# A change to a kernel

A Trainium2 kernel in Tile for eight cores. Each change is traced through the code before it is run; then its result is given, and at the end why.

## The reference

~~~python
import numpy as np
import jax
import jax.numpy as jnp
def _softmax(x, axis=-1):
    return jax.nn.softmax(x, axis=axis)
def _gelu(x):
    return jax.nn.gelu(x, approximate=True)
def _silu(x):
    return jax.nn.silu(x)
def _sigmoid(x):
    return jax.nn.sigmoid(x)
def _layernorm(x, axis=-1, eps=1e-05):
    m = jnp.mean(x, axis=axis, keepdims=True)
    v = jnp.var(x, axis=axis, keepdims=True)
    return (x - m) / jnp.sqrt(v + eps)
def _scatter_add(tgt, idx, src, axis=0):
    return tgt.at[idx].add(src)
def _segment_sum(src, seg, n):
    return jax.ops.segment_sum(src, seg, n)
kernel_name = 'mk_seq_postln_d1_jaxref_r4_a902ff'
def setup_float32(seed: int=0):
    np.random.seed(seed)
    _w = jnp.asarray
    def _L0_attn_setup():
        import jax, jax.numpy as jnp
        import numpy as np
        DIM = 256
        N_HEADS = 16
        HEAD_DIM = DIM // N_HEADS
        SCALE = HEAD_DIM ** (-0.5)
        key = jax.random.key(0)
        k1, k2, k3 = jax.random.split(key, 3)
        x = jax.random.normal(k1, (4, 512, DIM), dtype=jnp.float32)
        w_qkv = jax.random.normal(k2, (DIM, 3 * DIM), dtype=jnp.float32) * DIM ** (-0.5)
        w_proj = jax.random.normal(k3, (DIM, DIM), dtype=jnp.float32) * DIM ** (-0.5)
        b_proj = jnp.zeros((DIM,), dtype=jnp.float32)
        return {'x': x, 'w_qkv': w_qkv, 'w_proj': w_proj, 'b_proj': b_proj}
    _L0_attn_in = _L0_attn_setup()
    def _L0_ffn_setup():
        import jax, jax.numpy as jnp
        import numpy as np
        B, C, D = (2, 512, 256)
        I = 512
        E, K = (8, 2)
        CF = 1.25
        key = jax.random.key(0)
        k1, k2, k3, k4 = jax.random.split(key, 4)
        scale = 0.02
        return {'hidden_states': jax.random.normal(k1, (B, C, D), jnp.float32), 'Wg': jax.random.normal(k2, (E, D), jnp.float32) * scale, 'W1': jax.random.normal(k3, (E, D, 2 * I), jnp.float32) * scale, 'W2': jax.random.normal(k4, (E, I, D), jnp.float32) * scale}
    _L0_ffn_in = _L0_ffn_setup()
    _d = {'L0_attn_x': _L0_attn_in['x'], 'L0_attn_w_qkv': _L0_attn_in['w_qkv'], 'L0_attn_w_proj': _L0_attn_in['w_proj'], 'L0_attn_b_proj': _L0_attn_in['b_proj'], 'L0_ffn_Wg': _L0_ffn_in['Wg'], 'L0_ffn_W1': _L0_ffn_in['W1'], 'L0_ffn_W2': _L0_ffn_in['W2']}
    _x0 = _d['L0_attn_x']
    _d['L0_attn_x'] = jax.random.normal(jax.random.fold_in(jax.random.key(0), 1), (32, 512, 256), dtype=_x0.dtype)
    del _x0
    return _d
def reference_float32(L0_attn_x, L0_attn_w_qkv, L0_attn_w_proj, L0_attn_b_proj, L0_ffn_Wg, L0_ffn_W1, L0_ffn_W2):
    def _L0_attn_ref(x, w_qkv, w_proj, b_proj):
        import jax, jax.numpy as jnp
        import numpy as np
        DIM = 256
        N_HEADS = 16
        HEAD_DIM = DIM // N_HEADS
        SCALE = HEAD_DIM ** (-0.5)
        b, s, d = x.shape
        qkv = (x @ w_qkv).reshape(b, s, 3, N_HEADS, HEAD_DIM)
        q, k, v = jnp.moveaxis(qkv, 2, 0)
        scores = jnp.einsum('bqhd,bkhd->bhqk', q, k) * SCALE
        attn = jax.nn.softmax(scores, axis=-1)
        out = jnp.einsum('bhqk,bkhd->bqhd', attn, v).reshape(b, s, d)
        return out @ w_proj + b_proj
    def _L0_ffn_ref(hidden_states, Wg, W1, W2):
        import jax, jax.numpy as jnp
        import numpy as np
        B, C, D = (2, 512, 256)
        I = 512
        E, K = (8, 2)
        CF = 1.25
        Bx, Cx, d = hidden_states.shape
        N = Bx * Cx
        cap = int(N * K * CF / E)
        x = hidden_states.reshape(N, d)
        logits = x @ Wg.T
        top_v, top_i = jax.lax.top_k(logits, K)
        gates = jax.nn.softmax(top_v, axis=-1)
        flat_e = top_i.reshape(N * K)
        gates_f = gates.reshape(N * K)
        tok = jnp.repeat(jnp.arange(N), K)
        onehot = jax.nn.one_hot(flat_e, E, dtype=jnp.int32)
        pos = jnp.cumsum(onehot, axis=0) - 1
        pos_f = jnp.take_along_axis(pos, flat_e[:, None], axis=1)[:, 0]
        keep = pos_f < cap
        pos_safe = jnp.where(keep, pos_f, cap)
        exp_batches = jnp.zeros((E, cap, d), x.dtype).at[flat_e, pos_safe].set(x[tok], mode='drop')
        h = jnp.einsum('ecd,edf->ecf', exp_batches, W1)
        inp, gate = jnp.split(h, 2, axis=-1)
        h = jax.nn.gelu(inp, approximate=False) * gate
        exp_out = jnp.einsum('eci,eid->ecd', h, W2)
        gathered = exp_out[flat_e, jnp.minimum(pos_safe, cap - 1)]
        contrib = jnp.where(keep, gates_f, 0.0)[:, None] * gathered
        out = jax.ops.segment_sum(contrib, tok, num_segments=N)
        return out.reshape(Bx, Cx, d)
    x = L0_attn_x
    x = _layernorm(x + _L0_attn_ref(x, L0_attn_w_qkv, L0_attn_w_proj, L0_attn_b_proj), axis=-1)
    x = _layernorm(x + _L0_ffn_ref(x, L0_ffn_Wg, L0_ffn_W1, L0_ffn_W2), axis=-1)
    return x
_drawn_inputs = setup_float32
def setup_float32(seed=0):
    import zlib
    import numpy as np
    out = dict(_drawn_inputs(seed))
    spreads = {'L0_attn_b_proj': (0.0, 0.1)}
    factors = {'L0_ffn_Wg': 3.652, 'L0_ffn_W1': 3.188, 'L0_ffn_W2': 3.181}
    for name, (base, spread) in spreads.items():
        noise = np.random.default_rng([zlib.crc32(name.encode()), seed]).standard_normal(out[name].shape)
        drawn = base * np.exp(spread * noise) if base else spread * noise
        out[name] = jnp.asarray(drawn.astype(out[name].dtype))
    for name, factor in factors.items():
        out[name] = (out[name] * factor).astype(out[name].dtype)
    return out
def setup_inputs():
    return {k: jnp.asarray(v).astype(jnp.bfloat16) for k, v in setup_float32(0).items()}
def reference(**inputs):
    out = reference_float32(**{k: v.astype(jnp.float32) for k, v in inputs.items()})
    return jax.tree.map(lambda v: v.astype(jnp.bfloat16), out)
~~~

## The kernel

This version passes the check below.

~~~python
from concourse import mybir, bass
from concourse.bass import IndirectOffsetOnAxis
from concourse.ap import dram_disjoint_views
BF = mybir.dt.bfloat16
F32 = mybir.dt.float32
I32 = mybir.dt.int32
U32 = mybir.dt.uint32
AF = mybir.ActivationFunctionType
ALU = mybir.AluOpType
AX = mybir.AxisListType
ET = mybir.EngineType
EPS = 1e-5
NB = 4
NT = 16
NU = 2
UB = NB // NU
UT = NT // NU
R = 512 * UB
NJ = 2 * UT + 7
CAP = 5120
DEN_LO = 1e-24
DEN_HI = 1e33
HP = 400
NOSYNC = mybir.DependencyInfo(mybir.DependencyClass.NoSync, mybir.DependencyReason.DATA)
WHY = "the value is clamped or a count where it is made"
def input_shard_spec():
    return {"L0_attn_x": (("core_a", "core_b", "hbm"), None, None)}
def kernel(tc, ins, outs):
    nc = tc.nc
    x_d = ins["L0_attn_x"]
    wqkv_d = ins["L0_attn_w_qkv"]
    wp_d = ins["L0_attn_w_proj"]
    bp_d = ins["L0_attn_b_proj"]
    wg_d = ins["L0_ffn_Wg"]
    w1_d = ins["L0_ffn_W1"]
    w2_d = ins["L0_ffn_W2"]
    out = outs[0]
    from contextlib import ExitStack
    st = ExitStack()
    cp = st.enter_context(tc.sbuf_pool(name="const", bufs=1))
    ps = st.enter_context(tc.tile_pool(name="ps", bufs=1, space=bass.MemoryType.PSUM))
    dr = st.enter_context(tc.tile_pool(name="dr", bufs=1, space=bass.MemoryType.DRAM))
    def pm(shape, dt=F32):
        return ps.tile(shape, dt, tag="m", bufs=3, name="m")
    V, G, S, P = nc.vector, nc.gpsimd, nc.scalar, nc.tensor
    x_sb = [cp.tile([128, 4, 256], BF, name=f"x_sb{b}") for b in range(NB)]
    def load_x(b):
        nc.sync.dma_start(out=x_sb[b][:], in_=x_d[b].rearrange("(t p) d -> p t d", p=128))
    load_x(0)
    wq_raw = cp.tile([128, 2, 768], BF, name="wq_raw")
    nc.scalar.dma_start(out=wq_raw[:], in_=wqkv_d.rearrange("(c p) f -> p c f", p=128))
    for b in range(1, NB):
        load_x(b)
    wp_pad = cp.tile([128, 4, 264], BF, name="wp_pad")
    G.memset(wp_pad[:], 0.0)
    wp_v = wp_d.rearrange("(m q a p r) d -> p q r m a d", m=2, q=2, a=2, p=2)
    wg_raw = cp.tile([8, 256], BF, name="wg_raw")
    brow = cp.tile([1, 264], BF, name="brow")
    bT = cp.tile([128, 2], BF, name="bT")
    for j in range(4):
        for m in range(2):
            nc.scalar.dma_start(out=wp_pad[32 * j:32 * j + 16, 2 * m:2 * m + 2, 0:256], in_=wp_v[j // 2][j % 2][:, m])
    nc.scalar.dma_start(out=wg_raw[:], in_=wg_d[:, :])
    nc.scalar.dma_start(out=brow[:, 0:256], in_=bp_d[:].unsqueeze(0))
    nc.scalar.dma_start(out=bT[:], in_=bp_d.rearrange("(c p) -> p c", p=128))
    ident = cp.tile([128, 128], BF, name="ident")
    G.memset(ident[:], 0.0)
    G.affine_select(out=ident[:], in_=ident[:], compare_op=ALU.not_equal, fill=1.0, base=0,
                    pattern=[[-1, 128]], channel_multiplier=1)
    hrow = cp.tile([128, 4], F32, name="hrow")
    for a in range(4):
        V.tensor_reduce(hrow[:, a:a + 1], ident[:].rearrange("p (j a r) -> p j a r", a=4, r=16)[:, :, a, :],
                        axis=AX.XY, op=ALU.add)
    v_aug = [cp.tile([128, 4, 16, 32], BF, name=f"v_aug{b}") for b in range(2)]
    for b in range(2):
        G.memset(v_aug[b][:], 1.0)
    upper = cp.tile([128, 128], BF, name="upper")
    G.memset(upper[:], 0.0)
    G.affine_select(out=upper[:], in_=upper[:], compare_op=ALU.is_ge, fill=1.0, base=0,
                    pattern=[[-1, 128]], channel_multiplier=1)
    ones = cp.tile([128, 128], BF, name="ones")
    V.memset(ones[:], 1.0)
    it = cp.tile([128, 8], I32, name="it")
    G.iota(it[:], pattern=[[-1, 8]], base=8, channel_multiplier=0)
    w8 = cp.tile([128, 8], F32, name="w8")
    V.tensor_copy(w8[:], it[:])
    er = cp.tile([128, 8], F32, name="er")
    V.tensor_scalar(er[:], w8[:], -float(R), 8.0 * R, op0=ALU.mult, op1=ALU.add)
    itj = cp.tile([1, NJ], I32, name="itj")
    G.iota(itj[:], pattern=[[1, NJ]], base=0, channel_multiplier=0)
    jt = cp.tile([1, NJ], F32, name="jt")
    V.tensor_copy(jt[:], itj[:])
    itr = cp.tile([128, 8, 8], I32, name="itr")
    G.iota(itr[:], pattern=[[1, 8], [-1, 8]], base=0, channel_multiplier=0)
    tri = cp.tile([128, 8, 8], F32, name="tri")
    V.tensor_scalar(tri[:], itr[:], 0.0, None, op0=ALU.is_gt)
    negh = cp.tile([128, NT], F32, name="negh")
    V.memset(negh[:], -0.5)
    reset = cp.tile([128, 8, 4], F32, name="reset")
    V.memset(reset[:], 1.0)
    V.memset(reset[:, :, 0:1], 0.0)
    zero8 = cp.tile([128, 8], F32, name="zero8")
    V.memset(zero8[:], 0.0)
    zero = cp.tile([128, 256], BF, name="zero")
    V.memset(zero[:], 0.0)
    x1 = cp.tile([128, NT, 256], BF, name="x1")
    mv = cp.tile([128, NT, 2], F32, name="mv")
    rstd = cp.tile([128, NT], F32, name="rstd")
    lraw = cp.tile([128, NT, 8], F32, name="lraw")
    den = cp.tile([128, 16, 16], F32, name="den")
    oh = [cp.tile([128, NT, 8], F32, name=f"oh{k}") for k in range(2)]
    pos = cp.tile([128, NT, 8], F32, name="pos")
    gt = [cp.tile([128, NT], F32, name=f"gt{k}") for k in range(2)]
    cnt = [cp.tile([128, 8], F32, name=f"cnt{b}") for b in range(NB)]
    tb = [cp.tile([128, 8], F32, name=f"tb{u}") for u in range(NU)]
    wreg = [cp.tile([1, NJ], I32, name=f"wreg{u}") for u in range(NU)]
    rreg = [cp.tile([1, NJ], I32, name=f"rreg{u}") for u in range(NU)]
    hs = cp.tile([128, NJ, 2, 512], BF, name="hs")
    wall = cp.tile([128, 8, 3072], BF, name="wall")
    wallf = wall[:].rearrange("p e f -> p (e f)")
    xs_d = [dr.tile([8 * R, 256], BF, name=f"xs_d{u}") for u in range(NU)]
    ys_d = [dr.tile([NJ * 128, 256], BF, name=f"ys_d{u}") for u in range(NU)]
    yviews = [dram_disjoint_views(ys_d[u], NJ) for u in range(NU)]
    iw = cp.tile([128, 2, 264], BF, name="iw")
    swg = cp.tile([128, 8], F32, name="swg")
    def setup_proj():
        G.memset(iw[:], 0.0)
        for c in range(2):
            V.tensor_copy(iw[:, c, 128 * c:128 * c + 128], ident[:])
            t = pm([128, 8], BF)
            P.transpose(t[:], wg_raw[:, 128 * c:128 * c + 128], ident[0:8, 0:8])
            V.tensor_copy(iw[:, c, 256:264], t[:])
        for g in range(4):
            t = pm([128, 2, 128], BF)
            for c in range(2):
                P.transpose(t[:, c, :], wp_pad[:, g, 128 * c:128 * c + 128], ident[:])
            wpT = ap.tile([128, 2, 128], BF, name="wpT", bufs=2)
            V.tensor_copy(wpT[:], t[:])
            t2 = pm([128, 8])
            for c in range(2):
                P.matmul(t2[:], lhsT=wpT[:, c, :], rhs=iw[:, c, 256:264], start=c == 0, stop=c == 1)
            V.tensor_copy(wp_pad[:, g, 256:264], t2[:])
        t = pm([1, 8])
        for c in range(2):
            P.matmul(t[:], lhsT=bT[:, c:c + 1], rhs=iw[:, c, 256:264], start=c == 0, stop=c == 1)
        V.tensor_copy(brow[:, 256:264], t[:])
        t = pm([128, 8])
        for c in range(2):
            P.matmul(t[:], lhsT=ones[:], rhs=iw[:, c, 256:264], start=c == 0, stop=c == 1)
        V.tensor_copy(swg[:], t[:])
    def load_expert(e):
        nc.sync.dma_start(out=wall[:, e, 0:2048].rearrange("p (c f) -> p c f", c=2),
                          in_=w1_d[e].rearrange("(c p) f -> p c f", p=128))
        nc.sync.dma_start(out=wall[:, e, 2048:3072].rearrange("p (c d) -> p c d", c=4),
                          in_=w2_d[e].rearrange("(c p) d -> p c d", p=128))
    def clear_xs(u, e):
        nc.sync.dma_start(out=xs_d[u][R * e:R * e + R, :].rearrange("(t p) d -> p t d", p=128),
                          in_=zero[:].unsqueeze(1).to_broadcast([128, R // 128, 256]))
    T = {}
    def prep_items(b, guard=False):
        def xt():
            xT = ap.tile([128, 2, 512], BF, name="xT", bufs=3)
            T["xT", b] = xT
            for c in range(2):
                t = pm([128, 512], BF)
                for k in range(4):
                    P.transpose(t[:, 128 * k:128 * k + 128], x_sb[b][:, k, 128 * c:128 * c + 128], ident[:])
                V.tensor_copy(xT[:, c, :], t[:])
        def v(k):
            xT = T["xT", b]
            t = pm([128, 2, 256])
            for s in range(2):
                for c in range(2):
                    P.matmul(t[:, s, :], lhsT=xT[:, c, 128 * (k + s):128 * (k + s) + 128], rhs=wq_raw[:, c, 512:768],
                             start=c == 0, stop=c == 1)
            V.tensor_copy(v_aug[b % 2][:, k:k + 2, :, 0:16], t[:].rearrange("p s (h r) -> p s h r", r=16))
        def q(m):
            if m == 0:
                T["q", b] = ap.tile([128, 2, 512], BF, name="q", bufs=2)
            t = pm([128, 512])
            for c in range(2):
                P.matmul(t[:], lhsT=wq_raw[:, c, 128 * m:128 * m + 128], rhs=T["xT", b][:, c, :], start=c == 0, stop=c == 1)
            V.tensor_copy(T["q", b][:, m, :], t[:])
        def k(m):
            if m == 0:
                T["k", b] = ap.tile([128, 8, 512], BF, name="k", bufs=2)
            t = pm([128, 512])
            for c in range(2):
                P.matmul(t[:], lhsT=wq_raw[:, c, 256 + 128 * m:384 + 128 * m], rhs=T["xT", b][:, c, :], start=c == 0, stop=c == 1)
            kf = ap.tile([128, 512], BF, name="kf", bufs=2)
            V.tensor_copy(kf[:], t[:])
            for a in range(4):
                V.tensor_scalar(T["k", b][:, 4 * m + a, :], kf[:], hrow[:, a:a + 1], None, op0=ALU.mult)
        vs = [lambda: v(0), lambda: v(2)]
        if guard:
            return [xt] + vs + [lambda: prep_guard(b)]
        return [xt, lambda: q(0), lambda: k(0), lambda: v(0), lambda: v(2), lambda: q(1), lambda: k(1)]
    def prep_guard(b):
        xT = T["xT", b]
        indcol = ap.tile([128, 1], F32, name="indcol")
        V.tensor_reduce(indcol[:], ident[:].rearrange("p (j r) -> p j r", r=32)[:, :, 16], axis=AX.X, op=ALU.add)
        pads = []
        for i in range(2):
            dst = ap.tile([128, 8, 512], BF, name="k", bufs=2)
            for g in range(4):
                m, a = g // 2, g % 2
                w = ap.tile([128, 2, 4, 32], BF, name="wpad", bufs=1)
                V.memset(w[:], 0.0)
                for c in range(2):
                    for j in range(4):
                        h = 256 * i + 128 * m + 64 * (j % 2) + 32 * a + 16 * (j // 2)
                        V.tensor_copy(w[:, c, j, 0:16], wq_raw[:, c, h:h + 16])
                t = pm([128, 512])
                for c in range(2):
                    P.matmul(t[:], lhsT=w[:, c].rearrange("p j r -> p (j r)"), rhs=xT[:, c, :], start=c == 0, stop=c == 1)
                if i == 0:
                    V.tensor_copy(dst[:, g, :], t[:])
                else:
                    V.tensor_scalar(dst[:, g, :], t[:], indcol[:], None, op0=ALU.add)
            pads.append(dst)
        qT, kT = pads
        for qt in range(4):
            mx = ap.tile([128, 16], F32, name="mx", bufs=1)
            for h in range(16):
                g, j = h // 4, h % 4
                t = pm([128, 512])
                P.matmul(t[:], lhsT=qT[32 * j:32 * j + 32, g, 128 * qt:128 * qt + 128],
                         rhs=kT[32 * j:32 * j + 32, g, :], start=True, stop=True)
                V.tensor_reduce(mx[:, h:h + 1], t[:], axis=AX.X, op=ALU.max)
            mm = ap.tile([128, 16, 32], BF, name="mm", bufs=1)
            V.memset(mm[:], 0.0)
            V.tensor_scalar(mm[:, :, 16], mx[:], -1.0, None, op0=ALU.mult)
            t = pm([128, 4, 128], BF)
            for g in range(4):
                P.transpose(t[:, g, :], mm[:, 4 * g:4 * g + 4, :].rearrange("p j r -> p (j r)"), ident[:])
            V.tensor_tensor(qT[:, 0:4, 128 * qt:128 * qt + 128], qT[:, 0:4, 128 * qt:128 * qt + 128], t[:], op=ALU.add)
        T["q", b], T["k", b] = qT, kT
    def attention(b, fillers, guard=False):
        pend, fi = None, 0
        def av_step(g, kc, es, behind=None):
            if kc == 0:
                T["av"] = ps.tile([128, 512], F32, tag="av", bufs=1, name="av")
            av = T["av"]
            for j in range(4):
                i = P.matmul(av[32 * j:32 * j + 32, :], lhsT=v_aug[b % 2][:, kc, 8 * (g // 2) + 4 * (j % 2) + 2 * (g % 2) + j // 2, :],
                         rhs=es[j // 2][:, j % 2, :], start=kc == 0, stop=kc == 3)
                if behind is not None:
                    tc.add_manual_dep(i.ins, behind.ins.name, NOSYNC, reason="the four heads run side by side")
            if kc == 3:
                a = ap.tile([128, 512], F32, name="avs", bufs=4)
                V.tensor_copy(a[:], av[:])
                normalise(b, g, a)
        def normalise(b, g, a):
            dd = dr.tile([4, 512], F32, name="dd", bufs=3)
            nc.sync.dma_start(out=dd[:, :], in_=a[16:128:32, :])
            dn = den[:, 4 * b + g, :]
            nc.sync.dma_start(out=dn, in_=dd.rearrange("h (a f) -> (h a) f", f=16))
            rec = ap.tile([128, 16], F32, name="rec", bufs=3)
            V.reciprocal(rec[:], dn)
            rd = dr.tile([4, 512], F32, name="rd", bufs=3)
            nc.sync.dma_start(out=rd.rearrange("h (a f) -> (h a) f", f=16), in_=rec[:])
            rb = ap.tile([128, 512], F32, name="rb", bufs=3)
            for j in range(4):
                nc.sync.dma_start(out=rb[32 * j:32 * j + 32, :], in_=rd[j:j + 1, :].to_broadcast([32, 512]))
            oT = ap.tile([128, 512], BF, name="oT", bufs=6)
            G.tensor_tensor(oT[:], a[:], rb[:], op=ALU.mult)
            T["oT", b, g] = oT
        steps = [(g, kc) for g in range(4) for kc in range(4)]
        for s, (g, kc) in enumerate(steps):
            with tc.high_priority(offset=HP):
                es = []
                for pr in range(2):
                    sc = ps.tile([128, 2, 512], F32, tag="sc", bufs=2, name="sc")
                    for jj in range(2):
                        if guard:
                            rows, gq, gk = slice(32 * (2 * pr + jj), 32 * (2 * pr + jj) + 32), g, g
                        else:
                            rows, gq, gk = slice(64 * jj, 64 * jj + 64), g // 2, 2 * g + pr
                        qk = P.matmul(sc[:, jj, :], lhsT=T["k", b][rows, gk, 128 * kc:128 * kc + 128],
                                 rhs=T["q", b][rows, gq, :], start=True, stop=True)
                    e = ap.tile([128, 2, 512], BF, name="e", bufs=6)
                    S.activation(e[:], sc[:], AF.Exp, scale=0.25)
                    es.append(e)
                if pend:
                    av_step(*pend, behind=qk)
                pend = (g, kc, es)
            while fi * 16 < len(fillers) * (s + 1):
                fillers[fi]()
                fi += 1
        with tc.high_priority(offset=HP):
            av_step(*pend)
    def tail_items(b):
        def proj(k):
            n = 4 * b + k
            xT = T["xT", b]
            y = pm([128, 264])
            P.matmul(y[:], lhsT=ones[0:1, :], rhs=brow[:], start=True, stop=False)
            for c in range(2):
                P.matmul(y[:], lhsT=xT[:, c, 128 * k:128 * k + 128], rhs=iw[:, c, :], start=False, stop=False)
            for g in range(4):
                P.matmul(y[:], lhsT=T["oT", b, g][:, 128 * k:128 * k + 128], rhs=wp_pad[:, g, :], start=False, stop=g == 3)
            bn = ap.tile([128, 6], F32, name="bn", bufs=4)
            V.bn_stats(bn[:], y[:, 0:256])
            V.bn_aggr(mv[:, n, :], bn[:])
            ve = ap.tile([128, 1], F32, name="ve", bufs=4)
            V.tensor_scalar(ve[:], mv[:, n, 1:2], EPS, None, op0=ALU.add)
            G.tensor_tensor(rstd[:, n:n + 1], ve[:], negh[:, 0:1], op=ALU.pow)
            V.tensor_copy(lraw[:, n, :], y[:, 256:264])
            V.tensor_scalar(x1[:, n, :], y[:, 0:256], mv[:, n, 0:1], rstd[:, n:n + 1], op0=ALU.subtract, op1=ALU.mult)
        return [lambda k=k: proj(k) for k in range(4)]
    def bc(a, n=4):
        return a.unsqueeze(2).to_broadcast([128, n, 8])
    def bce(a, n=4):
        return a.unsqueeze(1).to_broadcast([128, n, 8])
    def t8(name, n=4):
        return rp.tile([128, n, 8], F32, name=name, bufs=1)
    def tn(name, n=4):
        return rp.tile([128, n], F32, name=name, bufs=1)
    def route(b, tag):
        with tc.high_priority(offset=HP):
            route_(b, tag)
    def route_(b, tag):
        u, sl = b // UB, slice(4 * b, 4 * b + 4)
        lg = t8("lg")
        V.tensor_tensor(lg[:], bc(mv[:, sl, 0]), bce(swg[:]), op=ALU.mult)
        V.tensor_tensor(lg[:], lraw[:, sl, :], lg[:], op=ALU.subtract)
        V.tensor_tensor(lg[:], lg[:], bc(rstd[:, sl]), op=ALU.mult)
        top = []
        src = lg
        for k in range(2):
            m = tn(f"m{k}")
            V.tensor_reduce(m[:], src[:], axis=AX.X, op=ALU.max)
            eq = t8(f"eq{k}")
            V.tensor_tensor(eq[:], src[:], bc(m[:]), op=ALU.is_equal)
            V.tensor_tensor(eq[:], eq[:], bce(w8[:]), op=ALU.mult)
            c = tn(f"c{k}")
            V.tensor_reduce(c[:], eq[:], axis=AX.X, op=ALU.max)
            V.tensor_tensor(oh[k][:, sl, :], bce(w8[:]), bc(c[:]), op=ALU.is_equal)
            top.append(m)
            if k == 0:
                l2 = t8("l2")
                V.scalar_tensor_tensor(l2[:], oh[0][:, sl, :], -1e30, lg[:], op0=ALU.mult, op1=ALU.add)
                src = l2
        sel = rp.tile([128, 4, 8], BF, name="sel", bufs=1)
        V.tensor_tensor(sel[:], oh[0][:, sl, :], oh[1][:, sl, :], op=ALU.add)
        pre = pm([128, 2, 4, 8])
        P.matmul(pre[:, 0].rearrange("p t e -> p (t e)"), lhsT=upper[:], rhs=sel[:].rearrange("p t e -> p (t e)"), start=True, stop=True)
        P.matmul(pre[:, 1].rearrange("p t e -> p (t e)"), lhsT=ones[:], rhs=sel[:].rearrange("p t e -> p (t e)"), start=True, stop=True)
        totc = rp.tile([128, 8, 4], F32, name="totc", bufs=1)
        V.tensor_copy(totc[:], pre[:, 1].rearrange("p t e -> p e t"))
        cum = rp.tile([128, 8, 4], F32, name="cum", bufs=1)
        V.tensor_tensor_scan(cum[:].rearrange("p e t -> p (e t)"), reset[:].rearrange("p e t -> p (e t)"),
                             totc[:].rearrange("p e t -> p (e t)"), 0.0, op0=ALU.mult, op1=ALU.add)
        carry = zero8 if b % UB == 0 else cnt[b - 1]
        ps_ = pos[:, sl, :]
        V.tensor_tensor(ps_, cum[:].rearrange("p e t -> p t e"), totc[:].rearrange("p e t -> p t e"), op=ALU.subtract)
        V.tensor_tensor(ps_, ps_, pre[:, 0], op=ALU.add)
        V.tensor_tensor(ps_, ps_, bce(carry[:]), op=ALU.add)
        V.tensor_tensor(cnt[b][:], carry[:], cum[:, :, 3], op=ALU.add)
        slotf = t8("slotf")
        V.tensor_tensor(slotf[:], ps_, bce(er[:]), op=ALU.add)
        slots = []
        for k in range(2):
            w = t8(f"w{k}")
            V.tensor_tensor(w[:], slotf[:], oh[k][:, sl, :], op=ALU.mult)
            sf = tn(f"sf{k}")
            V.tensor_reduce(sf[:], w[:], axis=AX.X, op=ALU.add)
            si = rp.tile([128, 4], U32, name=f"si{k}", bufs=2)
            V.tensor_copy(si[:], sf[:])
            slots.append(si)
        for n in range(4):
            for k in range(2):
                i = G.indirect_dma_start(out=xs_d[u][:, :], out_offset=IndirectOffsetOnAxis(ap=slots[k][:, n:n + 1], axis=0),
                                         in_=x1[:, 4 * b + n, :], in_offset=None)
                key = f"scatter{u}{tag}"
                tc.declare_no_dep(i.ins, group=key, reason="every assignment has a slot of its own")
                tc.add_to_no_dep_group(key, i.ins)
        d = tn("d")
        V.tensor_tensor(d[:], top[1][:], top[0][:], op=ALU.subtract)
        th = tn("th")
        S.activation(th[:], d[:], AF.Tanh, scale=-0.5)
        V.tensor_scalar(gt[0][:, sl], th[:], 0.5, 0.5, op0=ALU.mult, op1=ALU.add)
        V.tensor_scalar(gt[1][:, sl], th[:], -0.5, 0.5, op0=ALU.mult, op1=ALU.add)
    def table(u):
        c = cnt[u * UB + UB - 1]
        ti = rp.tile([128, 8], I32, name="ti", bufs=1)
        V.tensor_scalar(ti[:], c[:], 127.0, None, op0=ALU.add)
        V.tensor_scalar(ti[:], ti[:], 7, None, op0=ALU.arith_shift_right)
        tf = rp.tile([128, 8], F32, name="tf", bufs=1)
        V.tensor_copy(tf[:], ti[:])
        tcum = rp.tile([128, 8], F32, name="tcum", bufs=1)
        V.tensor_tensor_scan(tcum[:], ones[:, 0:8], tf[:], 0.0, op0=ALU.mult, op1=ALU.add)
        ge = rp.tile([1, NJ, 8], F32, name="ge", bufs=1)
        V.tensor_tensor(ge[:], tcum[0:1, :].unsqueeze(1).to_broadcast([1, NJ, 8]),
                        jt[:].unsqueeze(2).to_broadcast([1, NJ, 8]), op=ALU.is_le)
        ef = rp.tile([1, NJ], F32, name="ef", bufs=1)
        V.tensor_reduce(ef[:], ge[:], axis=AX.X, op=ALU.add)
        V.tensor_scalar(ef[:], ef[:], 7.0, None, op0=ALU.min)
        V.tensor_scalar(wreg[u][:], ef[:], 3072.0, None, op0=ALU.mult)
        V.tensor_tensor(ge[:], ge[:], tf[0:1, :].unsqueeze(1).to_broadcast([1, NJ, 8]), op=ALU.mult)
        bf = rp.tile([1, NJ], F32, name="bf", bufs=1)
        V.tensor_reduce(bf[:], ge[:], axis=AX.X, op=ALU.add)
        V.tensor_tensor(bf[:], jt[:], bf[:], op=ALU.subtract)
        V.tensor_scalar(bf[:], bf[:], 128.0, None, op0=ALU.mult)
        V.scalar_tensor_tensor(bf[:], ef[:], float(R), bf[:], op0=ALU.mult, op1=ALU.add)
        V.tensor_scalar(rreg[u][:], bf[:], 8.0 * R - 128.0, None, op0=ALU.min)
        V.tensor_tensor(tb[u][:], tcum[:], tf[:], op=ALU.subtract)
        V.tensor_scalar(tb[u][:], tb[u][:], 128.0, None, op0=ALU.mult)
    def regs(t, j0, eng, hi):
        n = min(8, NJ - j0)
        return nc.values_load_multi_w_load_instructions(t[0:1, j0:j0 + n], engines=[eng], min_val=0, max_val=hi,
                                                        skip_runtime_bounds_check_because=WHY)[1]
    def moe_regs(u, what):
        pe, sp = [], []
        for j0 in range(0, NJ, 8):
            pe.extend(regs(wreg[u], j0, ET.PE, 7 * 3072))
            if what == "all":
                sp.extend(regs(rreg[u], j0, ET.SP, 8 * R - 128))
        return pe, sp
    def moe1a(u, j, rg):
        with tc.high_priority(offset=60):
            xg = rp.tile([128, 256], BF, name="xg", bufs=6)
            nc.sync.dma_start(out=xg[:], in_=xs_d[u][bass.ds(rg[1][j], 128), :])
            t = pm([128, 2, 128], BF)
            for c in range(2):
                P.transpose(t[:, c, :], xg[:, 128 * c:128 * c + 128], ident[:])
            xgT = rp.tile([128, 2, 128], BF, name="xgT", bufs=4)
            V.tensor_copy(xgT[:], t[:])
        T["xgT", j] = xgT
    def moe1b(u, j, rg, direct):
        pe, xgT = rg[0], T["xgT", j]
        if direct or j >= NJ // 2:
            h = ps.tile([128, 2, 512], F32, tag="sc", bufs=2, name="h")
            hh = [h[:, 0, :], h[:, 1, :]]
        else:
            hh = [pm([128, 512])[:] for i in range(2)]
        for i in range(2):
            for c in range(2):
                P.matmul(hh[i], lhsT=xgT[:, c, :], rhs=wallf[:, bass.ds(pe[j] + (c * 1024 + i * 512), 512)],
                         start=c == 0, stop=c == 1)
        if direct:
            gl = rp.tile([128, 512], BF, name="gl", bufs=2)
            S.activation(gl[:], hh[0], AF.Gelu)
            V.tensor_tensor(hs[:, j, 0, :], gl[:], hh[1], op=ALU.mult)
        else:
            for i in range(2):
                V.tensor_copy(hs[:, j, i, :], hh[i])
    def moe1_items(u, rg, direct):
        AHEAD = 2
        def item(j):
            if j == 0:
                for i in range(AHEAD):
                    moe1a(u, i, rg())
            if j + AHEAD < NJ:
                moe1a(u, j + AHEAD, rg())
            moe1b(u, j, rg(), direct)
        return [lambda j=j: item(j) for j in range(NJ)]
    def gelus(j0, n):
        S.activation(hs[:, j0:j0 + n, 0, :], hs[:, j0:j0 + n, 0, :], AF.Gelu)
        for j in range(j0, j0 + n):
            V.tensor_tensor(hs[:, j, 0, :], hs[:, j, 0, :], hs[:, j, 1, :], op=ALU.mult)
    def moe2(u, j, rg):
        pe, _ = rg
        t = pm([128, 4, 128], BF)
        for c in range(4):
            P.transpose(t[:, c, :], hs[:, j, 0, 128 * c:128 * c + 128], ident[:])
        hT = rp.tile([128, 4, 128], BF, name="hT", bufs=2)
        V.tensor_copy(hT[:], t[:])
        y = pm([128, 256])
        for c in range(4):
            P.matmul(y[:], lhsT=hT[:, c, :], rhs=wallf[:, bass.ds(pe[j] + (2048 + c * 256), 256)], start=c == 0, stop=c == 3)
        ysb = rp.tile([128, 256], BF, name="ysb", bufs=3)
        S.copy(ysb[:], y[:])
        nc.sync.dma_start(out=yviews[u][j][128 * j:128 * j + 128, :], in_=ysb[:])
    rp = st.enter_context(tc.sbuf_pool(name="rp", bufs=1))
    with tc.sbuf_pool(name="ap", bufs=1) as ap:
        for f in prep_items(0):
            f()
        F = {b: [] for b in range(NB)}
        F[0] = [setup_proj] + prep_items(1)
        F[0] += [lambda: [load_expert(e) for e in range(8)]]
        F[0] += [lambda u=u, e=e: clear_xs(u, e) for u in range(NU) for e in range(8)]
        for b in range(1, NB):
            F[b] = tail_items(b - 1) + [lambda b=b: route(b - 1, "")]
            if b + 1 < NB:
                F[b] = F[b][:2] + prep_items(b + 1)[:3] + F[b][2:] + prep_items(b + 1)[3:]
            if b % UB == 0:
                F[b] += [lambda b=b: table(b // UB - 1)]
        rgs = {}
        def rg0():
            rgs[0] = moe_regs(0, "all")
        F[3] += [rg0] + moe1_items(0, lambda: rgs[0], False)
        for b in range(NB):
            attention(b, F[b])
        for f in tail_items(NB - 1):
            f()
        b1 = rp.tile([128, 2], F32, name="b1")
        dall = den[:].rearrange("p a f -> p (a f)")
        V.tensor_reduce(b1[:, 0:1], dall, axis=AX.X, op=ALU.max)
        V.tensor_reduce(b1[:, 1:2], dall, axis=AX.X, op=ALU.min)
        b2 = rp.tile([128, 2], F32, name="b2")
        V.tensor_scalar(b2[:, 0:1], b1[:, 0:1], DEN_HI, None, op0=ALU.is_gt)
        V.tensor_scalar(b2[:, 1:2], b1[:, 1:2], DEN_LO, None, op0=ALU.is_lt)
        bad = rp.tile([128, 1], BF, name="bad")
        V.tensor_tensor(bad[:], b2[:, 0:1], b2[:, 1:2], op=ALU.add)
        fp = pm([1, 1])
        P.matmul(fp[:], lhsT=bad[:], rhs=ones[:, 0:1], start=True, stop=True)
        fi = rp.tile([1, 1], I32, name="fi")
        V.tensor_copy(fi[:], fp[:])
        _, (flag,) = nc.values_load_multi_w_load_instructions(fi[:], min_val=0, max_val=1024, skip_runtime_bounds_check_because=WHY)
        with tc.If(flag > 0):
            for b in range(NB):
                for f in prep_items(b, True):
                    f()
                attention(b, [], True)
                for f in tail_items(b):
                    f()
                if b < NB - UB:
                    route(b, "x")
            table(0)
            rg = moe_regs(0, "all")
            for f in moe1_items(0, lambda: rg, False):
                f()
    for b in range(NB - UB, NB):
        if b == NB - 1:
            route(b, "")
    table(NU - 1)
    mp = st.enter_context(tc.sbuf_pool(name="mp", bufs=1))
    call = mp.tile([128, 8, 8], F32, name="call")
    ctot = mp.tile([128, 8], F32, name="ctot")
    V.tensor_tensor(ctot[:], cnt[UB - 1][:], cnt[NB - 1][:], op=ALU.add)
    with tc.collective(replica_groups=[list(range(8))], shared_outs=[call[:]], sems=1) as cc:
        (recv,) = cc.sems
        inc = cc.remote_dma_broadcast_einops(call[:], ctot[:], remote_sem=recv, repeat="R p f -> S p R f")
        cc.wait_inc(recv, inc, acquire=[call[:]])
    pid = V.partition_id()
    lower = mp.tile([128, 8, 8], F32, name="lower")
    V.tensor_tensor(lower[:], call[:].rearrange("p r e -> p e r"),
                    tri[:, bass.ds(pid, 1), :].to_broadcast([128, 8, 8]), op=ALU.mult)
    prev = mp.tile([128, NU, 8], F32, name="prev")
    V.tensor_reduce(prev[:, 0, :], lower[:], axis=AX.X, op=ALU.add)
    V.tensor_tensor(prev[:, 1, :], prev[:, 0, :], cnt[UB - 1][:], op=ALU.add)
    gsl = {}
    def gather_slots(u):
        sl = slice(UT * u, UT * u + UT)
        yrow = mp.tile([128, UT, 8], F32, name="yrow", bufs=1)
        V.tensor_tensor(yrow[:], pos[:, sl, :], bce(tb[u][:], UT), op=ALU.add)
        for k in range(2):
            w = mp.tile([128, UT, 8], F32, name="gw", bufs=2)
            V.tensor_tensor(w[:], yrow[:], oh[k][:, sl, :], op=ALU.mult)
            sf = mp.tile([128, UT], F32, name="gsf", bufs=2)
            V.tensor_reduce(sf[:], w[:], axis=AX.X, op=ALU.add)
            si = mp.tile([128, UT], U32, name=f"gs{k}", bufs=2)
            V.tensor_copy(si[:], sf[:])
            gsl[u, k] = si
    def gates(u):
        sl = slice(UT * u, UT * u + UT)
        kp = mp.tile([128, UT, 8], F32, name="kp", bufs=1)
        V.tensor_tensor(kp[:], pos[:, sl, :], bce(prev[:, u, :], UT), op=ALU.add)
        V.tensor_scalar(kp[:], kp[:], float(CAP), None, op0=ALU.is_lt)
        for k in range(2):
            w = mp.tile([128, UT, 8], F32, name="gw", bufs=2)
            V.tensor_tensor(w[:], kp[:], oh[k][:, sl, :], op=ALU.mult)
            sf = mp.tile([128, UT], F32, name="gsf", bufs=2)
            V.tensor_reduce(sf[:], w[:], axis=AX.X, op=ALU.add)
            V.tensor_tensor(gt[k][:, sl], gt[k][:, sl], sf[:], op=ALU.mult)
    fin = mp.tile([128, NT, 256], BF, name="fin")
    def combine(u, n0):
        n = UT * u + n0
        r = []
        for k in range(2):
            rk = mp.tile([128, 256], BF, name=f"r{k}", bufs=8)
            G.indirect_dma_start(out=rk[:], out_offset=None, in_=ys_d[u][:, :],
                                 in_offset=IndirectOffsetOnAxis(ap=gsl[u, k][:, n0:n0 + 1], axis=0))
            r.append(rk)
        z = mp.tile([128, 256], F32, name="z", bufs=4)
        V.scalar_tensor_tensor(z[:], r[0][:], gt[0][:, n:n + 1], x1[:, n, :], op0=ALU.mult, op1=ALU.add)
        V.scalar_tensor_tensor(z[:], r[1][:], gt[1][:, n:n + 1], z[:], op0=ALU.mult, op1=ALU.add)
        bn = mp.tile([128, 6], F32, name="bn2", bufs=4)
        V.bn_stats(bn[:], z[:])
        mv2 = mp.tile([128, 2], F32, name="mv2", bufs=4)
        V.bn_aggr(mv2[:], bn[:])
        rs2 = mp.tile([128, 1], F32, name="rs2", bufs=4)
        V.tensor_scalar(rs2[:], mv2[:, 1:2], EPS, None, op0=ALU.add)
        rr2 = mp.tile([128, 1], F32, name="rr2", bufs=4)
        G.tensor_tensor(rr2[:], rs2[:], negh[:, 0:1], op=ALU.pow)
        V.tensor_scalar(fin[:, n, :], z[:], mv2[:, 0:1], rr2[:], op0=ALU.subtract, op1=ALU.mult)
    W = 4
    def ship(q):
        ev = mp.tile([128, 8, W * 256], BF, name="ev", bufs=2)
        with tc.collective(replica_groups=[list(range(8))], shared_outs=[ev[:]], sems=1) as cc:
            (recv,) = cc.sems
            inc = cc.remote_dma_broadcast_einops(ev[:], fin[:, W * q:W * q + W, :].rearrange("p t d -> p (t d)"),
                                                 remote_sem=recv, repeat="R p f -> S p R f")
            cc.wait_inc(recv, inc, acquire=[ev[:]])
        for r in range(8):
            nc.sync.dma_start(out=out[4 * r + q].rearrange("(t p) d -> p t d", p=128),
                              in_=ev[:, r, :].rearrange("p (t d) -> p t d", t=W))
    rg = moe_regs(0, "pe")
    for j0 in range(0, NJ, 4):
        gelus(j0, min(4, NJ - j0))
    for j in range(NJ):
        moe2(0, j, rg)
    gather_slots(0)
    gates(0)
    rg = moe_regs(1, "all")
    LAG = 2
    m1 = moe1_items(1, lambda: rg, True)
    for j in range(NJ + LAG):
        if j < NJ:
            m1[j]()
        if j >= LAG:
            moe2(1, j - LAG, rg)
        if j >= 4 and j % 2 == 0 and (j - 4) // 2 < UT:
            combine(0, (j - 4) // 2)
    for q in range(UB):
        ship(q)
    gather_slots(1)
    gates(1)
    for q in range(UB):
        for n in range(4):
            combine(1, 4 * q + n)
        ship(UB + q)
    st.close()
~~~

## The check

Each version is built for the chip and then run in the instruction-level simulator with its race detector on. The run must end, and the outputs must be finite and agree with the reference within bounds. A version can fail by a data race, a semaphore race, a deadlock, NaN or inf, wrong values, a read of memory that it has not written, or a refusal by the build. The simulator fills memory that was never written with NaN and refuses most reads of bytes that still belong to an earlier tile. Tile gives a tile its slot at its first write; tiles of one tag take their slots in the order in which the code first writes them, while other ready work may be reordered; a deadlock over slots is found when the kernel is built.

## Change 1, to the kernel above

~~~diff
--- before.py
+++ after.py
@@ -20,7 +20,9 @@
 CAP = 5120
 DEN_LO = 1e-24
 DEN_HI = 1e33
+JA = 10
 HP = 400
+SYNC = mybir.DependencyInfo(mybir.DependencyClass.Sync, mybir.DependencyReason.DATA)
 NOSYNC = mybir.DependencyInfo(mybir.DependencyClass.NoSync, mybir.DependencyReason.DATA)
 WHY = "the value is clamped or a count where it is made"
 def input_shard_spec():
@@ -107,7 +109,7 @@
     mv = cp.tile([128, NT, 2], F32, name="mv")
     rstd = cp.tile([128, NT], F32, name="rstd")
     lraw = cp.tile([128, NT, 8], F32, name="lraw")
-    den = cp.tile([128, 16, 16], F32, name="den")
+    den = cp.tile([128, 8, 32], F32, name="den")
     oh = [cp.tile([128, NT, 8], F32, name=f"oh{k}") for k in range(2)]
     pos = cp.tile([128, NT, 8], F32, name="pos")
     gt = [cp.tile([128, NT], F32, name=f"gt{k}") for k in range(2)]
@@ -148,14 +150,18 @@
         for c in range(2):
             P.matmul(t[:], lhsT=ones[:], rhs=iw[:, c, 256:264], start=c == 0, stop=c == 1)
         V.tensor_copy(swg[:], t[:])
+    chain = []
+    def chained(i):
+        if len(chain) >= 2:
+            tc.add_manual_dep(i.ins, chain[-2].ins.name, SYNC, reason="small transfers stay quick")
+        chain.append(i)
+    def clear_xs(u, e):
+        chained(G.dma_start(out=xs_d[u][R * e:R * e + R, :].rearrange("(t p) d -> p t d", p=128),
+                            in_=zero[:].unsqueeze(1).to_broadcast([128, R // 128, 256])))
     def load_expert(e):
-        nc.sync.dma_start(out=wall[:, e, 0:2048].rearrange("p (c f) -> p c f", c=2),
-                          in_=w1_d[e].rearrange("(c p) f -> p c f", p=128))
-        nc.sync.dma_start(out=wall[:, e, 2048:3072].rearrange("p (c d) -> p c d", c=4),
-                          in_=w2_d[e].rearrange("(c p) d -> p c d", p=128))
-    def clear_xs(u, e):
-        nc.sync.dma_start(out=xs_d[u][R * e:R * e + R, :].rearrange("(t p) d -> p t d", p=128),
-                          in_=zero[:].unsqueeze(1).to_broadcast([128, R // 128, 256]))
+        for dst, src in ((wall[:, e, 0:2048].rearrange("p (c f) -> p c f", c=2), w1_d[e].rearrange("(c p) f -> p c f", p=128)),
+                         (wall[:, e, 2048:3072].rearrange("p (c d) -> p c d", c=4), w2_d[e].rearrange("(c p) d -> p c d", p=128))):
+            chained(G.dma_start(out=dst, in_=src))
     T = {}
     def prep_items(b, guard=False):
         def xt():
@@ -249,21 +255,42 @@
             if kc == 3:
                 a = ap.tile([128, 512], F32, name="avs", bufs=4)
                 V.tensor_copy(a[:], av[:])
-                normalise(b, g, a)
-        def normalise(b, g, a):
-            dd = dr.tile([4, 512], F32, name="dd", bufs=3)
-            nc.sync.dma_start(out=dd[:, :], in_=a[16:128:32, :])
-            dn = den[:, 4 * b + g, :]
-            nc.sync.dma_start(out=dn, in_=dd.rearrange("h (a f) -> (h a) f", f=16))
-            rec = ap.tile([128, 16], F32, name="rec", bufs=3)
+                if b == NB - 1 and g >= 2:
+                    normalise_here(b, g, a)
+                elif g % 2 == 0:
+                    T["a"] = a
+                else:
+                    normalise(b, g - 1, [T["a"], a])
+        def normalise(b, g, aa):
+            dd = dr.tile([8, 512], F32, name="dd", bufs=3)
+            for i, a in enumerate(aa):
+                nc.sync.dma_start(out=dd[4 * i:4 * i + 4, :], in_=a[16:128:32, :])
+            dn = den[:, 2 * b + g // 2, :]
+            nc.sync.dma_start(out=dn, in_=dd.rearrange("h (a f) -> (h a) f", f=32))
+            rec = ap.tile([128, 32], F32, name="rec", bufs=3)
             V.reciprocal(rec[:], dn)
-            rd = dr.tile([4, 512], F32, name="rd", bufs=3)
-            nc.sync.dma_start(out=rd.rearrange("h (a f) -> (h a) f", f=16), in_=rec[:])
-            rb = ap.tile([128, 512], F32, name="rb", bufs=3)
+            rd = dr.tile([8, 512], F32, name="rd", bufs=3)
+            nc.sync.dma_start(out=rd.rearrange("h (a f) -> (h a) f", f=32), in_=rec[:])
+            rb = ap.tile([128, 2, 512], F32, name="rb", bufs=1)
             for j in range(4):
-                nc.sync.dma_start(out=rb[32 * j:32 * j + 32, :], in_=rd[j:j + 1, :].to_broadcast([32, 512]))
+                nc.sync.dma_start(out=rb[32 * j:32 * j + 32, :, :],
+                                  in_=rd.rearrange("(i j) q -> j i q", j=4)[j].unsqueeze(0).to_broadcast([32, 2, 512]))
+            for i, a in enumerate(aa):
+                oT = ap.tile([128, 512], BF, name="oT", bufs=6)
+                G.tensor_tensor(oT[:], a[:], rb[:, i, :], op=ALU.mult)
+                T["oT", b, g + i] = oT
+        def normalise_here(b, g, a):
+            if g == 2:
+                T["dd"] = dr.tile([8, 512], F32, name="dd", bufs=3)
+            dd = T["dd"]
+            nc.sync.dma_start(out=dd[4 * g - 8:4 * g - 4, :], in_=a[16:128:32, :])
+            if g == 3:
+                nc.sync.dma_start(out=den[:, 2 * b + 1, :], in_=dd.rearrange("h (a f) -> (h a) f", f=32))
+            rf = pm([128, 512])
+            V.stream_shuffle(rf[:], a[:], [16 + i % 16 for i in range(32)])
+            V.reciprocal(rf[:], rf[:])
             oT = ap.tile([128, 512], BF, name="oT", bufs=6)
-            G.tensor_tensor(oT[:], a[:], rb[:], op=ALU.mult)
+            V.tensor_tensor(oT[:], a[:], rf[:], op=ALU.mult)
             T["oT", b, g] = oT
         steps = [(g, kc) for g in range(4) for kc in range(4)]
         for s, (g, kc) in enumerate(steps):
@@ -429,7 +456,7 @@
         T["xgT", j] = xgT
     def moe1b(u, j, rg, direct):
         pe, xgT = rg[0], T["xgT", j]
-        if direct or j >= NJ // 2:
+        if direct or j >= JA:
             h = ps.tile([128, 2, 512], F32, tag="sc", bufs=2, name="h")
             hh = [h[:, 0, :], h[:, 1, :]]
         else:
@@ -459,41 +486,59 @@
         S.activation(hs[:, j0:j0 + n, 0, :], hs[:, j0:j0 + n, 0, :], AF.Gelu)
         for j in range(j0, j0 + n):
             V.tensor_tensor(hs[:, j, 0, :], hs[:, j, 0, :], hs[:, j, 1, :], op=ALU.mult)
-    def moe2(u, j, rg):
-        pe, _ = rg
+    def moe2a(u, j):
         t = pm([128, 4, 128], BF)
         for c in range(4):
             P.transpose(t[:, c, :], hs[:, j, 0, 128 * c:128 * c + 128], ident[:])
-        hT = rp.tile([128, 4, 128], BF, name="hT", bufs=2)
-        V.tensor_copy(hT[:], t[:])
+        hT = rp.tile([128, 4, 128], BF, name="hT", bufs=3)
+        S.copy(hT[:], t[:])
+        T["hT", j] = hT
+    def moe2b(u, j, rg):
+        pe, hT = rg[0], T["hT", j]
         y = pm([128, 256])
         for c in range(4):
             P.matmul(y[:], lhsT=hT[:, c, :], rhs=wallf[:, bass.ds(pe[j] + (2048 + c * 256), 256)], start=c == 0, stop=c == 3)
-        ysb = rp.tile([128, 256], BF, name="ysb", bufs=3)
+        ysb = rp.tile([128, 256], BF, name="ysb", bufs=4)
         S.copy(ysb[:], y[:])
         nc.sync.dma_start(out=yviews[u][j][128 * j:128 * j + 128, :], in_=ysb[:])
+    def second_half(u, rg):
+        for j0 in range(0, NJ, 4):
+            gelus(j0, min(4, NJ - j0))
+        for j in range(NJ + 1):
+            if j < NJ:
+                moe2a(u, j)
+            if j >= 1:
+                moe2b(u, j - 1, rg)
     rp = st.enter_context(tc.sbuf_pool(name="rp", bufs=1))
     with tc.sbuf_pool(name="ap", bufs=1) as ap:
         for f in prep_items(0):
             f()
         F = {b: [] for b in range(NB)}
         F[0] = [setup_proj] + prep_items(1)
-        F[0] += [lambda: [load_expert(e) for e in range(8)]]
-        F[0] += [lambda u=u, e=e: clear_xs(u, e) for u in range(NU) for e in range(8)]
+        F[0] += [lambda e=e: load_expert(e) for e in range(8)]
+        F[0] += [lambda e=e: clear_xs(0, e) for e in range(8)]
         for b in range(1, NB):
             F[b] = tail_items(b - 1) + [lambda b=b: route(b - 1, "")]
             if b + 1 < NB:
                 F[b] = F[b][:2] + prep_items(b + 1)[:3] + F[b][2:] + prep_items(b + 1)[3:]
+            if b == 1:
+                F[b] += [lambda e=e: clear_xs(1, e) for e in range(8)]
             if b % UB == 0:
                 F[b] += [lambda b=b: table(b // UB - 1)]
         rgs = {}
         def rg0():
             rgs[0] = moe_regs(0, "all")
-        F[3] += [rg0] + moe1_items(0, lambda: rgs[0], False)
+        m1a = moe1_items(0, lambda: rgs[0], False)
+        F[3] += [rg0] + m1a[:JA]
         for b in range(NB):
             attention(b, F[b])
         for f in tail_items(NB - 1):
             f()
+        route(NB - 1, "")
+        table(NU - 1)
+        for f in m1a[JA:]:
+            f()
+        second_half(0, rgs[0])
         b1 = rp.tile([128, 2], F32, name="b1")
         dall = den[:].rearrange("p a f -> p (a f)")
         V.tensor_reduce(b1[:, 0:1], dall, axis=AX.X, op=ALU.max)
@@ -515,16 +560,13 @@
                 attention(b, [], True)
                 for f in tail_items(b):
                     f()
-                if b < NB - UB:
-                    route(b, "x")
-            table(0)
+                route(b, "x")
+            for u in range(NU):
+                table(u)
             rg = moe_regs(0, "all")
             for f in moe1_items(0, lambda: rg, False):
                 f()
-    for b in range(NB - UB, NB):
-        if b == NB - 1:
-            route(b, "")
-    table(NU - 1)
+            second_half(0, rg)
     mp = st.enter_context(tc.sbuf_pool(name="mp", bufs=1))
     call = mp.tile([128, 8, 8], F32, name="call")
     ctot = mp.tile([128, 8], F32, name="ctot")
@@ -596,21 +638,17 @@
         for r in range(8):
             nc.sync.dma_start(out=out[4 * r + q].rearrange("(t p) d -> p t d", p=128),
                               in_=ev[:, r, :].rearrange("p (t d) -> p t d", t=W))
-    rg = moe_regs(0, "pe")
-    for j0 in range(0, NJ, 4):
-        gelus(j0, min(4, NJ - j0))
-    for j in range(NJ):
-        moe2(0, j, rg)
     gather_slots(0)
     gates(0)
     rg = moe_regs(1, "all")
-    LAG = 2
     m1 = moe1_items(1, lambda: rg, True)
-    for j in range(NJ + LAG):
+    for j in range(NJ + 2):
         if j < NJ:
             m1[j]()
-        if j >= LAG:
-            moe2(1, j - LAG, rg)
+        if 1 <= j <= NJ:
+            moe2a(1, j - 1)
+        if j >= 2:
+            moe2b(1, j - 2, rg)
         if j >= 4 and j % 2 == 0 and (j - 4) // 2 < UT:
             combine(0, (j - 4) // 2)
     for q in range(UB):
~~~

### Trace

1. Hunks in order.
 - Constants: JA = 10, and a SYNC dependency class.
 - `den` goes from [128,16,16] to [128,8,32], 1024 B per partition either way.
 - `load_expert` and `clear_xs` move from the SP queue to `G.dma_start`, each chained behind the transfer two before it.
 - Attention: the head groups g are normalised in pairs. `dd` and `rd` become [8,512], `rec` [128,32], `rb` [128,2,512] with bufs=1. For b == 3 and g >= 2, `normalise_here` uses tag "m", `stream_shuffle`, and a product on V.
 - `moe1b` takes "sc" from j >= 10.
 - `moe2` splits into `moe2a`/`moe2b`, with hT bufs=3 and ysb bufs=4; `second_half` is new.
 - F lists: `clear_xs(1, e)` moves to F[1]; only ten moe1 items stay in F[3]. `route(3)`, `table(1)`, the other 13 items and `second_half(0)` now precede the If. The guarded block repeats all of that.
 - Tail: `moe_regs(0, "pe")` and the old gelu/moe2 loops go; the u=1 loop has two lags.

2. Is every `den` slot written before the guard reduction reads it? `dn = den[:, 2 * b + g // 2, :]` with g = 0 or 2 gives 0..5 for b = 0..2, and b = 3, g = 0 gives 6. In `normalise_here`, g = 3 writes `den[:, 2 * b + 1, :]`, slot 7. All eight are written. The source `dd` is filled in rows 0:4 (4g-8 at g=2) and 4:8 (g=3). With f=32, "(h a) f" is 8*16 = 128 rows of 32. The layout differs from before, but only max and min are taken.

3. Do the pair shapes agree? `rd` receives `rec` in the same (h a) f order, so row 4i+j is the reciprocal for head j of g+i. `rd.rearrange("(i j) q -> j i q", j=4)[j]` is [2,512], broadcast to [32,2,512], the shape of `rb[32*j:32*j+32, :, :]`. Then `rb[:, i, :]` multiplies `aa[i]` into `T["oT", b, g + i]`. The values match the old ones.

4. Is `T["a"]` right? For b < 3, even g stores and odd g calls `normalise(b, g - 1, [T["a"], a])`. For b = 3, g = 0 stores, g = 1 uses it, and g = 2, 3 go to the other branch. No stale tile is read.

5. Could rb bufs=1, avs bufs=4 or oT bufs=6 form a cycle? The second rb of batch b waits for the two G products of the first. Those need oT slots. oT(b+1,2) reuses oT(b,0), freed by the four proj items of b. F[1] has 4+1+7+8 = 20 items, the last proj being the seventh, reached by step 5; in F[3] they are items 0..3. oT(b+1,2) is produced at step 12 or later. avs: two pairs fill four slots, and the next even g waits for the first pair's products, which do not need that g. Each wait points back in code order, so no cycle appears.

6. `normalise_here`: does the shuffle pick the denominators? `v_aug` is 1.0 in columns 16..31, so rows 16..31 of each 32-row group of `av` hold the sum. The mask `16 + i % 16` has 32 entries in 16..31, so every output row receives its own quadrant's sum. The Trainium skill describes the DVE shuffle as a 32-way permute and lists STREAM_SHUFFLE at 1× for a PSUM operand too. `rf` is F32, 4 bytes, which satisfies the PSUM write-dtype rule. `V.reciprocal(rf, rf)` has one PSUM input, and `V.tensor_tensor(oT, a, rf)` has one SBUF and one PSUM input, within the limit of one PSUM tensor. No GpSimd instruction touches `rf`. The row tail 16..31 of oT becomes about 1, and meets zero rows of `wp_pad`.

7. Tag "m" with three banks: F[3] now has 4+1+1+10 = 16 items, one per step. rf(g=2) is first written in code order at step 12 before item 12; rf(g=3) after all items. The earlier m tiles nearest to each rf are moe1 transposes and hh pairs, which need only xs_d[0], table(0), wall and V copies; before them come those of proj and route for batch 2, and none of them is dependent on batch 3's oT. So rf's slot becomes free. PSUM is 3 + 4 + 1 = 8 banks, unchanged.

8. Split of moe1 at 10: item(9) runs moe1a(11) and moe1b(9); item(10) runs moe1a(12) and moe1b(10). xgT 10 and 11 stay held across the tail, two of four slots. From j = 10 `h` uses "sc", after attention(3) in code. Item 22 makes no moe1a, since 24 < 23 is false. Good.

9. Chained DMAs: each waits on an earlier chain entry, and the first two wait on nothing. The DMA finishes without the Pool queue's later instructions, so a wait on that queue resolves. `zero` is written by V before; `wall` and xs_d[0] are filled in F[0], ahead of the readers in F[3] and of route(0) in F[1]. xs_d[1] is cleared in F[1], before route(2) in F[3]. A cast is absent. W1 is 128×2 rows, a clear 128×8 rows, and at most about two are in flight; the Trainium skill warns of too many descriptors on the Pool queue but gives no count that this passes. Whether `DependencyClass.Sync` exists is not visible.

10. Moved route(3), table(1): route(3) reads cnt[2] and mv/rstd/lraw of 12..15, written by `tail_items(3)` just above. The If then reroutes all b under keys "scatter0x"/"scatter1x", rebuilds both tables, and repeats moe1 and `second_half(0, rg)`. Is hs clobbered if the If is taken after the in-place gelu? moe1 rewrites both halves of all 23 entries first. The u=1 registers load after the If, so rebuilt wreg[1] and rreg[1] are used.

11. `second_half`: gelus cover 0..22 (last call 20, n=3). moe2a(j) then moe2b(j-1), hT 3 slots with two live. In the u=1 loop at j=0 only m1[0]; j=1 moe2a(0); j=2 moe2a(1), moe2b(0); j=23 moe2a(22), moe2b(21); j=24 moe2b(22). T["hT", j] is written before each read, and `moe2a` reads hs written by the previous trip. combine(0, ·) reads ys_d[0], now complete earlier. At j = 4..18 the eight combines run.

12. Space: rb falls from 3*2048 to 4096 (-2048), rec rises 3*64 = 192, hT +1024, ysb +512. The sum while `ap` is open falls by 320 B. In the `mp` phase rp grows 1536 B where ap's roughly 60 KB are gone and mp takes about 57 KB, so the margin remains.

13. Weighing: no fault was found. The riskiest new access is the DVE shuffle from `a` into PSUM `rf`, closed by the F32 tile and the 32-entry mask inside a quadrant; next come the chained Pool DMAs, closed by each pointing only to an earlier entry. The forecast is that the version builds, ends and agrees with the reference.

Verdict before the run: it passes the check (chance of passing: 79 in 100).

### Result

The version passed the check.

## Why change 1 passed

A near version produced NaN or inf:

~~~text
concourse.bass_interp.WorkerFailure: Worker process crashed during simulation: 1 (exit code 1), 2 (exit code 1), 3 (exit code 1), 4 (exit code 1), 5 (exit code 1), 6 (exit code 1), 7 (exit code 1), 8 (exit code 1)
Worker 1 raised bass_rust.NonfiniteError: xs_d0_192 has 22784 nan elements, 69.53125%
(The other workers' errors are in this exception's `raised`, and on stderr.)
~~~

From that version to this one:

~~~diff
--- before.py
+++ after.py
@@ -104,4 +104,6 @@
     zero8 = cp.tile([128, 8], F32, name="zero8")
     V.memset(zero8[:], 0.0)
+    zero = cp.tile([128, 256], BF, name="zero")
+    V.memset(zero[:], 0.0)
     x1 = cp.tile([128, NT, 256], BF, name="x1")
     mv = cp.tile([128, NT, 2], F32, name="mv")
@@ -150,11 +152,15 @@
         V.tensor_copy(swg[:], t[:])
     chain = []
+    def chained(i):
+        if len(chain) >= 2:
+            tc.add_manual_dep(i.ins, chain[-2].ins.name, SYNC, reason="small transfers stay quick")
+        chain.append(i)
+    def clear_xs(u, e):
+        chained(G.dma_start(out=xs_d[u][R * e:R * e + R, :].rearrange("(t p) d -> p t d", p=128),
+                            in_=zero[:].unsqueeze(1).to_broadcast([128, R // 128, 256])))
     def load_expert(e):
         for dst, src in ((wall[:, e, 0:2048].rearrange("p (c f) -> p c f", c=2), w1_d[e].rearrange("(c p) f -> p c f", p=128)),
                          (wall[:, e, 2048:3072].rearrange("p (c d) -> p c d", c=4), w2_d[e].rearrange("(c p) d -> p c d", p=128))):
-            i = G.dma_start(out=dst, in_=src)
-            if len(chain) >= 2:
-                tc.add_manual_dep(i.ins, chain[-2].ins.name, SYNC, reason="small transfers stay quick")
-            chain.append(i)
+            chained(G.dma_start(out=dst, in_=src))
     T = {}
     def prep_items(b, guard=False):
@@ -510,9 +516,12 @@
         F = {b: [] for b in range(NB)}
         F[0] = [setup_proj] + prep_items(1)
-        F[0] += [lambda: [load_expert(e) for e in range(8)]]
+        F[0] += [lambda e=e: load_expert(e) for e in range(8)]
+        F[0] += [lambda e=e: clear_xs(0, e) for e in range(8)]
         for b in range(1, NB):
             F[b] = tail_items(b - 1) + [lambda b=b: route(b - 1, "")]
             if b + 1 < NB:
                 F[b] = F[b][:2] + prep_items(b + 1)[:3] + F[b][2:] + prep_items(b + 1)[3:]
+            if b == 1:
+                F[b] += [lambda e=e: clear_xs(1, e) for e in range(8)]
             if b % UB == 0:
                 F[b] += [lambda b=b: table(b // UB - 1)]
~~~

`route_` scatters only assigned rows into `xs_d[u]`: 1024 tokens × 2 = 2048 of 8192 rows. `moe1a` then reads whole blocks, `xs_d[u][bass.ds(rg[1][j], 128), :]`, for 23 values of j, so partly filled blocks bring in rows that no scatter wrote. From the check's text, memory never written holds NaN.

What keeps this right is `clear_xs`, which writes all R rows of each of the eight expert regions from `zero`. The change moves it from the SP queue to chained `G.dma_start` and puts the second half in F[1]. Its place still precedes each scatter: `clear_xs(0, e)` is in F[0] and route(0) in F[1]; `clear_xs(1, e)` is in F[1] and route(2) in F[3]. The scatters' no-dependency group holds scatters only, so the clear stays ordered before them.

The near version had neither `zero` nor `clear_xs`. Its message names `xs_d0_192` with 22784 NaN elements: 22784 / 256 = 89 rows of a 128-row block, 69.53125%, so 39 rows were scattered. The message does not name the reader, but the `xg` load in `moe1a` is the only printed line that reads `xs_d`. In the matmuls of `moe1b` and `moe2b` each output row uses only its own token's row, and `combine` gathers assigned rows only. The transposes in `moe1a` and `moe2a` run whole blocks against `ident`, and the message does not show whether a NaN row spreads there, so harm to the final output was not shown. What a chip holds in those rows was not run.

The trace in hindsight. The forecast was right. Step 9 decided it, by placing both clears before the scatters: "xs_d[1] is cleared in F[1], before route(2) in F[3]". It treated this as ordering only; it never said that `moe1a` reads rows that no scatter fills, and step 13 ranked the shuffle into `rf` first. Step 12's "mp takes about 57 KB" is false: the tiles of `mp` add up to about 55,200 B, with `ev` at 32,768; the conclusion stands. The pass settles step 9's doubts about `DependencyClass.Sync` and the Pool descriptor count for the build and simulator, not for the chip. Step 6's shuffle into PSUM likewise ran in the simulator.

To carry over. When a change moves or drops the clearing of a scatter buffer that is later read in fixed blocks, count the rows the scatter writes against the rows read, and check that a clear of every row still comes before the first scatter.
